# Cross-partition maximum of the attention keys moved from the Pool engine to a ones-matmul on TensorE, with its PSUM placement and semaphores

A Trainium2 kernel in raw Bass, reviewed for correctness before it was run.

## The reference

~~~python
import numpy as np
import jax
import jax.numpy as jnp
def _softmax(x, axis=-1):
    return jax.nn.softmax(x, axis=axis)
def _gelu(x):
    return jax.nn.gelu(x, approximate=True)
def _silu(x):
    return jax.nn.silu(x)
def _sigmoid(x):
    return jax.nn.sigmoid(x)
def _layernorm(x, axis=-1, eps=1e-05):
    m = jnp.mean(x, axis=axis, keepdims=True)
    v = jnp.var(x, axis=axis, keepdims=True)
    return (x - m) / jnp.sqrt(v + eps)
def _scatter_add(tgt, idx, src, axis=0):
    return tgt.at[idx].add(src)
def _segment_sum(src, seg, n):
    return jax.ops.segment_sum(src, seg, n)
kernel_name = 'mk_xattn_ffn_d1_seqx_r4_dfd509'
def setup_inputs(seed: int=0):
    np.random.seed(seed)
    _w = jnp.asarray
    def _rec_inputs():
        import jax
        import jax.numpy as jnp
        _rk = jax.random.key(seed)
        x = -7.109e-05 + 0.9999 * jax.random.normal(jax.random.fold_in(_rk, 1), (8, 256, 1024), jnp.float32)
        _lenS = 256 - jax.random.randint(jax.random.fold_in(_rk, 7), (8,), 0, max(1, 256 // 4) + 1, jnp.int32)
        _lenS2 = 256 - jax.random.randint(jax.random.fold_in(_rk, 8), (8,), 0, max(1, 256 // 4) + 1, jnp.int32)
        _ctx_4096P = jax.random.normal(jax.random.fold_in(_rk, 11), (8, 16, 1024), jnp.float32)
        _ctx_4096c = jax.random.dirichlet(jax.random.fold_in(_rk, 511), 0.3 * jnp.ones((16,), jnp.float32), (8, 256))
        _ctx_4096t = jnp.einsum('bsk,bkd->bsd', _ctx_4096c, _ctx_4096P)
        _ctx_4096t = _ctx_4096t * jax.lax.rsqrt(jnp.mean(jnp.square(_ctx_4096t)) + 1e-12) * 0.953939
        ctx_4096 = -2.6191e-05 + 0.999952 * (_ctx_4096t + 0.3 * jax.random.normal(jax.random.fold_in(_rk, 611), (8, 256, 1024), jnp.float32))
        return (x, ctx_4096)
    x, ctx_4096 = _rec_inputs()
    def _L0_xattn_setup():
        import jax, jax.numpy as jnp
        import numpy as np
        TEXT_DIM = 1024
        FEATURE_DIM = 1024
        def _xavier_uniform(key, shape):
            fan_in, fan_out = (shape[1], shape[0])
            limit = float(np.sqrt(6.0 / (fan_in + fan_out)))
            return jax.random.uniform(key, shape, jnp.float32, -limit, limit)
        key = jax.random.key(seed)
        k1, k2, k3, k4 = jax.random.split(key, 4)
        text = jax.random.normal(k1, (8, 512, TEXT_DIM), jnp.float32)
        features = jax.random.normal(k2, (8, 144, FEATURE_DIM), jnp.float32)
        Wq = _xavier_uniform(k3, (FEATURE_DIM, TEXT_DIM))
        bq = jnp.zeros((FEATURE_DIM,), jnp.float32)
        Wk = _xavier_uniform(k4, (FEATURE_DIM, FEATURE_DIM))
        bk = jnp.zeros((FEATURE_DIM,), jnp.float32)
        return {'text': text, 'features': features, 'Wq': Wq, 'bq': bq, 'Wk': Wk, 'bk': bk}
    _L0_xattn_all = _L0_xattn_setup()
    _L0_xattn_in = {k: v for k, v in _L0_xattn_all.items() if k in ('Wq', 'bq', 'Wk', 'bk')}
    del _L0_xattn_all
    def _L0_ffn_setup():
        import jax, jax.numpy as jnp
        import numpy as np
        BLOCK = 64
        NF4_CODE = jnp.array([-1.0, -0.6961928009986877, -0.5250730514526367, -0.39491748809814453, -0.28444138169288635, -0.18477343022823334, -0.09105003625154495, 0.0, 0.07958029955625534, 0.16093020141124725, 0.24611230194568634, 0.33791524171829224, 0.44070982933044434, 0.5626170039176941, 0.7229568362236023, 1.0], dtype=jnp.float32)
        def dequant_nf4(q, absmax, shape):
            w = NF4_CODE[q.reshape(-1)]
            w = w.reshape(-1, BLOCK) * absmax[:, None]
            return w.reshape(shape)
        key = jax.random.key(seed)
        ks = jax.random.split(key, 7)
        HD, M = (1024, 3584)
        nblk = HD * M // BLOCK
        x = jax.random.normal(ks[0], (2, 512, HD), dtype=jnp.float32)
        gate_q = jax.random.randint(ks[1], (M, HD), 0, 16, dtype=jnp.int32)
        up_q = jax.random.randint(ks[2], (M, HD), 0, 16, dtype=jnp.int32)
        down_q = jax.random.randint(ks[3], (HD, M), 0, 16, dtype=jnp.int32)
        gate_absmax = jax.random.uniform(ks[4], (nblk,), dtype=jnp.float32) * 0.05
        up_absmax = jax.random.uniform(ks[5], (nblk,), dtype=jnp.float32) * 0.05
        down_absmax = jax.random.uniform(ks[6], (nblk,), dtype=jnp.float32) * 0.05
        return {'x': x, 'gate_q': gate_q, 'gate_absmax': gate_absmax, 'up_q': up_q, 'up_absmax': up_absmax, 'down_q': down_q, 'down_absmax': down_absmax}
    _L0_ffn_all = _L0_ffn_setup()
    _L0_ffn_in = {k: v for k, v in _L0_ffn_all.items() if k in ('gate_q', 'gate_absmax', 'up_q', 'up_absmax', 'down_q', 'down_absmax')}
    del _L0_ffn_all
    return {'x': x, 'ctx_4096': ctx_4096, 'L0_xattn_Wq': _L0_xattn_in['Wq'], 'L0_xattn_bq': _L0_xattn_in['bq'], 'L0_xattn_Wk': _L0_xattn_in['Wk'], 'L0_xattn_bk': _L0_xattn_in['bk'], 'L0_ffn_gate_q': _L0_ffn_in['gate_q'], 'L0_ffn_gate_absmax': _L0_ffn_in['gate_absmax'], 'L0_ffn_up_q': _L0_ffn_in['up_q'], 'L0_ffn_up_absmax': _L0_ffn_in['up_absmax'], 'L0_ffn_down_q': _L0_ffn_in['down_q'], 'L0_ffn_down_absmax': _L0_ffn_in['down_absmax']}
def reference(x, ctx_4096, L0_xattn_Wq, L0_xattn_bq, L0_xattn_Wk, L0_xattn_bk, L0_ffn_gate_q, L0_ffn_gate_absmax, L0_ffn_up_q, L0_ffn_up_absmax, L0_ffn_down_q, L0_ffn_down_absmax):
    import jax
    import jax.numpy as jnp
    def _L0_xattn_ref(text, features, Wq, bq, Wk, bk):
        import jax, jax.numpy as jnp
        import numpy as np
        TEXT_DIM = 1024
        FEATURE_DIM = 1024
        def _xavier_uniform(key, shape):
            fan_in, fan_out = (shape[1], shape[0])
            limit = float(np.sqrt(6.0 / (fan_in + fan_out)))
            return jax.random.uniform(key, shape, jnp.float32, -limit, limit)
        Q = jnp.einsum('btx,dx->btd', text, Wq) + bq
        K = jnp.einsum('bpx,dx->bpd', features, Wk) + bk
        scale = 1.0 / jnp.sqrt(jnp.asarray(K.shape[-1], K.dtype))
        scores = jnp.einsum('btd,bpd->btp', Q, K) * scale
        attn = jax.nn.softmax(scores, axis=-1)
        attended = jnp.einsum('btp,bpd->btd', attn, features)
        return attended
    def _L0_ffn_ref(x, gate_q, gate_absmax, up_q, up_absmax, down_q, down_absmax):
        import jax, jax.numpy as jnp
        import numpy as np
        BLOCK = 64
        NF4_CODE = jnp.array([-1.0, -0.6961928009986877, -0.5250730514526367, -0.39491748809814453, -0.28444138169288635, -0.18477343022823334, -0.09105003625154495, 0.0, 0.07958029955625534, 0.16093020141124725, 0.24611230194568634, 0.33791524171829224, 0.44070982933044434, 0.5626170039176941, 0.7229568362236023, 1.0], dtype=jnp.float32)
        def dequant_nf4(q, absmax, shape):
            w = NF4_CODE[q.reshape(-1)]
            w = w.reshape(-1, BLOCK) * absmax[:, None]
            return w.reshape(shape)
        HD = x.shape[-1]
        M = gate_q.shape[0]
        Wg = dequant_nf4(gate_q, gate_absmax, (M, HD))
        Wu = dequant_nf4(up_q, up_absmax, (M, HD))
        Wd = dequant_nf4(down_q, down_absmax, (HD, M))
        g = jnp.einsum('bsh,mh->bsm', x, Wg)
        u = jnp.einsum('bsh,mh->bsm', x, Wu)
        h = jax.nn.silu(g) * u
        return jnp.einsum('bsm,hm->bsh', h, Wd)
    x = x + _L0_xattn_ref(_layernorm(x, axis=-1), ctx_4096, L0_xattn_Wq, L0_xattn_bq, L0_xattn_Wk, L0_xattn_bk)
    x = x + _L0_ffn_ref(_layernorm(x, axis=-1), L0_ffn_gate_q, L0_ffn_gate_absmax, L0_ffn_up_q, L0_ffn_up_absmax, L0_ffn_down_q, L0_ffn_down_absmax)
    return x
_drawn_inputs = setup_inputs
def setup_inputs(seed=0):
    import zlib
    import numpy as np
    out = dict(_drawn_inputs(seed))
    spreads = {'L0_xattn_bq': (0.0, 0.423), 'L0_xattn_bk': (0.0, 0.8)}
    factors = {}
    for name, (base, spread) in spreads.items():
        noise = np.random.default_rng([zlib.crc32(name.encode()), seed]).standard_normal(out[name].shape)
        drawn = base * np.exp(spread * noise) if base else spread * noise
        out[name] = jnp.asarray(drawn.astype(out[name].dtype))
    for name, factor in factors.items():
        out[name] = (out[name] * factor).astype(out[name].dtype)
    return out
~~~

## The kernel before

This version passed the check below.

Parts that the change does not touch are left out, as marked.

~~~python
from contextlib import ExitStack
import numpy as np
import concourse.bass as bass
from concourse import mybir
ALU = mybir.AluOpType
ACT = mybir.ActivationFunctionType
AX = mybir.AxisListType
F32 = mybir.dt.float32
F16 = mybir.dt.float16
BF16 = mybir.dt.bfloat16
I32 = mybir.dt.int32
P = 128
BANK = 512
BATCH, SEQ, DIM = 8, 256, 1024
HID = 3584
QBLOCK = 64
TOK = BATCH * SEQ
KT = DIM // P
NT = TOK // P
TB = SEQ // P
CH = HID // P
KB = DIM // QBLOCK
MB = HID // QBLOCK
EPS = 1e-5
SCORE_SCALE = float(DIM) ** -0.5
X_SCALE = 1024.0
W_SCALE = 1024.0
H_BOUND_SCALE = 2.0 ** -7
A_BOUND = 2.0 ** 15
W_BOUND = 2.0 ** 15
R_BOUND = 2.0 ** 15
K_BOUND = 2.0 ** 14
P_SCALE = 1024.0
TINY = 1e-15
RSQRT_SEED = 0x5F3759DF
NEWTON_STEPS = 3
ZERO_CODE = 7.0
FACTORS = [
# ... lines 39 to 44 left out
SQUARES = [(0, 0), (1, 0), (0, 1), (1, 1), (2, 0), (3, 0), (2, 1), (3, 1), (2, 2), (3, 2)]
READY = [max(n for n, (f, _) in enumerate(SQUARES) if f == i) + 1 for i in range(len(FACTORS))]
NF = len(FACTORS)
OPS = len(SQUARES)
STEPS = NF + 1
SQ_RING = 4
Q_RING, HALF_RING, SLOTS = 3, 5, 9
ROW_BANK, COL_BANK = 4, 3
PARTS = ((0, 0), (0, 1), (1, 0))
HALVES = DIM // BANK
PRODUCTS = 7
Y_RING = 4
NBLK = TOK // BANK
PAIRS = BATCH // 2
X2_SCALE = 512.0
T_RING = 4
T_PLACES = ((0, 8, 16, 24, 32, 40, 48), (96, 80, 56, 64, 72, 104, 88))
LATE = tuple((BATCH - 3, j) for j in (3, 5, 4, 6)) + tuple((BATCH - 2, j) for j in (3, 5, 0, 1, 2, 4, 6)) + tuple((BATCH - 1, j) for j in (0, 3, 5, 1, 2, 4, 6))
LATE_BANKS = (0, 1, 0, 1, 5, 1, 5, 1, 5, 1, 5, 1, 5, 7, 0, 7, 0, 7)
STORED = 7 * (BATCH - 3) + 3
LATE_SLOTS = 11
STAGES = CH
PIECES = 7
SPLIT_STEPS = 14
QUADRANTS = ((0, 0), (1, 0), (1, 1), (0, 1))
A11, A21, A22, A12, SUM_1, SUM_2, SUM_3, SUM_4 = range(8)
PIECE_BUF = (A11, SUM_1, SUM_2, A12, SUM_3, SUM_4, A22)
GATE_UP_UNITS = 4 * STAGES
GATE_UP_PIECES = PIECES * STAGES
DOWN_UNITS = HALVES * CH
FIRST_SLOTS = PIECES
SLOT_COUNT = 2 * PIECES * STAGES
CH_PAIRS = CH // 2
H_A11, H_A22, H_S1, H_A12, H_S3, H_S2, H_S4 = range(PRODUCTS)
FORM_HI_AT = {H_A11: 8, H_A22: 10, H_S1: 13, H_A12: 15, H_S3: 17, H_S2: 19, H_S4: 21}
FORM_SUM_AT = (12, 14, 16, 18)
P1, P5, P6, P2, P7, P3, P4 = range(PRODUCTS)
EVICTS = (P2, P7, P3, P4)
GROUP_FORM = (H_A11, H_A12, H_S4, H_S1, H_S2, H_S3, H_A22)
GROUP_QUAD = (0, 1, 2, 3, 3, 0, 1)
GROUP_SUM = (None, None, None, None, 0, 1, 2)
GROUP_OUT = (None, (0, 0), (0, 1), (1, 0), (0, 1), (1, 1), (1, 0))
FRESH_GROUPS, KEPT_GROUPS, ROW_GROUPS, PRE_GROUPS, PART_OF = (0, 2, 3), (2, 3), (1, 4, 5, 6), (4, 5, 6), {4: 2, 6: 3}
SAVED_IN_W = 2
CREDIT, FULL, FORMS_END = (9, 14), (35, 50), 9
DOWN_STEPS = PRODUCTS * CH_PAIRS
DOWN_SQ_RING = 6
ATTEND_PHASES = 10
HIDDEN_PHASE = ATTEND_PHASES * BATCH
DOWN_PHASE = HIDDEN_PHASE + SLOT_COUNT
# ... lines 95 to 172 left out
class Units:
    def __init__(self, nc, stack):
        def sb(name, shape, dt):
            return stack.enter_context(nc.sbuf_tensor(name, shape, dt))
        def sem(name):
            return stack.enter_context(nc.semaphore(name))
# ... lines 179 to 251 left out
def factor(nc, dve, un, t, u, i):
# ... lines 253 to 272 left out
    first = PIECES * (u // 4) if u < GATE_UP_UNITS else GATE_UP_PIECES + u - GATE_UP_UNITS
    wait(dve, un.s_wlo, last_piece_in(buf, first) + 1)
    wait(dve, un.s_add, 4 * min(u // 4, STAGES))
    nc.vector.scalar_tensor_tensor(out=un.w[:, buf, :].rearrange("p (b j) -> p b j", j=QBLOCK),
                                   in0=un.q[:, u % Q_RING, :].rearrange("p (b j) -> p b j", j=QBLOCK), scalar=-ZERO_CODE,
                                   in1=s, op0=ALU.add, op1=ALU.mult).then_inc(un.s_fac, 1)
def difference(nc, dve, un, t, v):
    dve.wait_ge(un.s_fac, STEPS * (GATE_UP_UNITS + v + 1))
    w = un.w[:, v % 4, :]
    nc.vector.tensor_tensor(w, w, t.saved[v - 3 * CH_PAIRS], ALU.subtract).then_inc(un.s_dif, 1)
def unit_done(eng, un, v):
    if v < 3 * CH_PAIRS:
# ... lines 285 to 287 left out
def combine(nc, dve, un, stage, out, left, right, op):
    wait(dve, un.s_wlo, last_piece_in(out, PIECES * stage) + 1)
    wait(dve, un.s_add, 4 * stage)
    nc.vector.tensor_tensor(un.w[:, out, :], un.w[:, left, :], un.w[:, right, :], op).then_inc(un.s_add, 1)
def piece_hi(nc, act, un, t, z):
# ... lines 293 to 298 left out
    else:
        unit_done(act, un, z - GATE_UP_PIECES)
    wait(act, un.s_turned[z % HALF_RING], 16 * (z // HALF_RING))
    nc.scalar.copy(un.halves[:, z % HALF_RING, 0, :], source_of(un, t, z)).then_inc(un.s_whi, 1)
def piece_hi_dve(nc, dve, un, t, z):
# ... lines 304 to 306 left out
def piece_lo(nc, dve, un, t, z):
    if high_on_dve(z):
        dve.wait_ge(un.s_dhi, highs_on(True, z))
    else:
        dve.wait_ge(un.s_whi, highs_on(False, z))
    nc.vector.scalar_tensor_tensor(out=un.halves[:, z % HALF_RING, 1, :], in0=source_of(un, t, z), scalar=1.0,
                                   in1=un.halves[:, z % HALF_RING, 0, :], op0=ALU.mult, op1=ALU.subtract).then_inc(un.s_wlo, 1)
def decode_dve(nc, dve, un, t):
    for stage in range(STAGES):
# ... lines 316 to 521 left out
PLAN = Plan()
SUM_AT = [4 * CH_PAIRS - 4 + n for n in range(3 * CH_PAIRS)]
# ... lines 524 to 532 left out
def xattn_ffn_kernel(nc, x, ctx, Wq, bq, Wk, bk, gate_q, gate_absmax, up_q, up_absmax, down_q, down_absmax, out, ys, xs, hs, yp):
    with ExitStack() as whole:
        def sb(name, shape, dt):
            return whole.enter_context(nc.sbuf_tensor(name, shape, dt))
        def sem(name):
            return whole.enter_context(nc.semaphore(name))
# ... lines 539 to 547 left out
        T = sb("T", [P, 112 * KB_16], F16)
# ... lines 549 to 562 left out
        t.ps = whole.enter_context(nc.psum_tensor("ps", [P, 8, BANK], F32))
# ... lines 564 to 605 left out
        t.s_tt = [sem(f"s_tt{i}") for i in range(T_RING)]
        t.s_ts = [sem(f"s_ts{i}") for i in range(T_RING)]
        t.s_yn, t.s_tadd, t.s_thi, t.s_tlo, t.s_tp, t.s_tph, t.s_tpl, t.s_mm, t.s_yscale, t.s_store = (
            sem(n) for n in ("s_yn", "s_tadd", "s_thi", "s_tlo", "s_tp", "s_tph", "s_tpl", "s_mm", "s_yscale", "s_store"))
        with ExitStack() as attn:
            def sba(name, shape, dt):
                return attn.enter_context(nc.sbuf_tensor(name, shape, dt))
            t.a_in = sba("a_in", [P, 1], F32)
            t.a_out = sba("a_out", [P, 1], F32)
            t.query_col = sba("query_col", [P, KT], F32)
            t.r_out = sba("r_out", [P, 1], F32)
            t.r_in = sba("r_in", [P, 1], F32)
            t.bias_dot = sba("bias_dot", [P, 1], F32)
            t.kmax = sba("kmax", [P, 1], F32)
            t.kall = sba("kall", [P, 1], F32)
            t.stats = sba("stats2", [P, TB, 2, 6], F32)
            t.mv2 = sba("mv2", [P, TB, 2], F32)
            t.rstd2, t.shift2, t.guess2, t.var2 = (sba(n, [P, TB], F32) for n in ("rstd2", "shift2", "guess2", "var2"))
            prepare(nc, t, un)
            streams = Shared()
            streams.dve = Stream(decode_dve(nc, nc.vector, un, t), PLAN.dve)
            streams.act = Stream(decode_act(nc, nc.scalar, un, t), PLAN.act)
            then = feed_forward(nc, t, un, streams, attn)
            first = attend(nc, t, un, streams, then, attn)
            with nc.Block() as block:
                @block.sync
                def _(sp):
                    first.sync(sp)
                    then.sync(sp)
                @block.gpsimd
                def _(pool):
# ... lines 637 to 650 left out
def prepare(nc, t, un):
    with ExitStack() as st:
        def sb(name, shape, dt):
            return st.enter_context(nc.sbuf_tensor(name, shape, dt))
        def sem(name):
            return st.enter_context(nc.semaphore(name))
        ps = t.ps
        BANKS = [COL_BANK, *range(ROW_BANK, ROW_BANK + HALVES)]
        BANKS += [i for i in range(KT) if i not in BANKS]
        XQ = 4
        EARLY_SUMS = 4
        SPLITS_FIRST = 6
        BY_BANK, BIAS_AT = 2, 6
        bqk = sb("bqk", [P, 2, KT], F32)
        prod = sb("prod", [P, KT], F32)
        bsum = sb("bsum", [P, 1], F32)
        ones = sb("ones", [P, P], F32)
        xsum = sb("xsum", [P, NT], F32)
        xdev = sb("xdev", [P, NT], F32)
        minus_mean = sb("minus_mean", [P, NT], F32)
        w_in = sb("w_in", [P, 2], F32)
        Sg = sb("Sg", [P, CH], F32)
        Su = sb("Su", [P, CH], F32)
        Rs = sb("Rs", [P, CH], F32)
        wmax = sb("wmax", [P, 3, KT], F32)
        top = sb("top", [P, 5], F32)
        topall = sb("topall", [P, 5], F32)
        rtop = sb("rtop", [P, 4], F32)
        spare = un.wS[:, :, :, :, :].rearrange("p s a k m -> p (s a k m)")
        sums = spare[:, 4 * BANK:12 * BANK].bitcast(F32).rearrange("p (m d) -> p m d", m=2)
        dump = spare[:, 12 * BANK:14 * BANK].bitcast(BF16)
        sd_rows = spare[:, 14 * BANK:14 * BANK + 2 * KT * MB].bitcast(F32).rearrange("p (k b) -> p k b", k=KT)
# ... lines 683 to 710 left out
        with nc.Block() as block:
            @block.sync
            def _(sp):
# ... lines 714 to 732 left out
                sp.wait_ge(s_split_used, 3)
                sp.dma_start(t.keys[:, :, :], t.ctx_t[0]).then_inc(s_keys, 16)
            @block.scalar
            def _(act):
                act.dma_start(bqk[:, 0, :], t.bq.rearrange("(k p) -> p k", p=P),
                              allow_slow_non_contiguous=True).then_inc(s_b, 16)
                act.dma_start(bqk[:, 1, :], t.bk.rearrange("(k p) -> p k", p=P),
                              allow_slow_non_contiguous=True).then_inc(s_b, 16)
                def x_sum(i):
                    if i % (NT // XQ) == 0:
                        act.wait_ge(s_x[i * XQ // NT], 16 if i < NT // 2 else 64)
                    wait(act, s_xsum, i)
                    nc.scalar.activation(dump[:, :], x_tile(i), ACT.Identity, accum_out=xsum[:, i:i + 1]).then_inc(s_xsum, 1)
                def x_square(i):
# ... lines 747 to 757 left out
                for k in range(KT):
                    wait(act, s_split_lo, k)
                    wait(act, s_rows, k)
                    nc.scalar.activation(wq16(k)[:, 0, :], wq(k), ACT.Copy, scale=w_in[:, 0:1])
                    nc.scalar.activation(wk16(k)[:, 0, :], wk(k)[:, BANK:DIM], ACT.Copy, scale=w_in[:, 1:2]).then_inc(s_split_hi, 1)
# ... lines 763 to 774 left out
            def _(pool):
                nc.gpsimd.memset(t.ident[:, :], 0.0).then_inc(s_id, 1)
                nc.gpsimd.memset(ones[:, :], 1.0).then_inc(s_id, 1)
                pool.wait_ge(s_id, 2)
                nc.gpsimd.affine_select(out=t.ident[:, :], in_=t.ident[:, :], compare_op=ALU.not_equal, fill=1.0, base=0,
                                        pattern=[[-1, P]], channel_multiplier=1).then_inc(s_id, 1)
                pool.wait_ge(s_top, 1)
                nc.gpsimd.partition_all_reduce(topall[:, 2:5], top[:, 2:5], P, bass.bass_isa.ReduceOp.max).then_inc(s_topall, 1)
                pool.wait_ge(s_top, 2)
                nc.gpsimd.partition_all_reduce(topall[:, 0:2], top[:, 0:2], P, bass.bass_isa.ReduceOp.max).then_inc(s_topall, 1)
                pool.wait_ge(s_kmax, 1)
                nc.gpsimd.partition_all_reduce(t.kall[:, :], t.kmax[:, :], P, bass.bass_isa.ReduceOp.max)
            @block.tensor
# ... lines 788 to 826 left out
            def _(dve):
# ... lines 828 to 832 left out
                def lo_parts(h, scale):
                    for n, i in enumerate(BANKS):
                        dve.wait_ge(s_ahi, h * KT + n + 1)
                        cols = slice(h * BANK, (h + 1) * BANK)
                        nc.vector.scalar_tensor_tensor(out=t.A[:, 1, i, cols], in0=ps[:, i, :], scalar=scale,
                                                       in1=t.A[:, 0, i, cols], op0=ALU.mult, op1=ALU.subtract).then_inc(s_alo, 1)
                def bias_sums(k):
                    for j, row in enumerate((wq(k), wk(k))):
# ... lines 841 to 846 left out
                def unit_scales():
# ... lines 848 to 858 left out
                    link(nc.vector.tensor_reduce(top[:, 1:2], sd_rows[:, :, :], axis=AX.XY, op=ALU.max, apply_absolute_value=True))
                    nc.vector.tensor_scalar(top[:, 1:2], top[:, 1:2], TINY, None, ALU.max).then_inc(s_top, 1)
                def down_scales():
                    dve.wait_ge(s_topall, 2)
# ... lines 863 to 883 left out
                nc.vector.tensor_reduce(top[:, 4:5], bqk[:, 0, :], axis=AX.X, op=ALU.max, apply_absolute_value=True)
                nc.vector.tensor_scalar(top[:, 2:4], top[:, 2:4], TINY, None, ALU.max).then_inc(s_top, 1)
                bias_sums(0)
                dve.wait_ge(s_topall, 1)
# ... lines 888 to 912 left out
                link(nc.vector.tensor_tensor(prod[:, :], bqk[:, 0, :], bqk[:, 1, :], ALU.mult))
                nc.vector.reduce_sum(bsum[:, :], prod[:, :], axis=AX.X).then_inc(s_sums, 1)
                dve.wait_ge(s_keys, 16)
                nc.vector.tensor_reduce(t.kmax[:, :], t.keys[:, :, :], axis=AX.XY, op=ALU.max,
                                        apply_absolute_value=True).then_inc(s_kmax, 1)
                dve.wait_ge(s_xdev, NT)
                link(nc.vector.tensor_scalar(t.mv[:, :, 1], xdev[:, :], 1.0 / DIM, None, ALU.mult))
# ... lines 920 to 933 left out
def y_scales(nc, dve, t, b, link):
    wait(dve, t.s_yn, TB * b)
    for i in range(TB):
        last = nc.vector.bn_aggr(t.mv2[:, i, :], t.stats[:, i, :, :].rearrange("p a b -> p (a b)"))
# ... lines 938 to 942 left out
def y_normalise(nc, act, t, b, i):
    act.wait_ge(t.s_yscale, b + 1)
    wait(act, t.s_tlo, min(PIECES * b, STORED))
    wait(act, t.s_tp, sum(row < b for row, _ in LATE))
    nc.scalar.activation(t.yn[:, i].rearrange("p h d -> p (h d)"), y_rows(t, b)[:, i, :], ACT.Identity,
                         scale=t.rstd2[:, i:i + 1], bias=t.shift2[:, i:i + 1]).then_inc(t.s_yn, 1)
def t_sum(nc, pool, t, b, n):
    pool.wait_ge(t.s_yn, TB * (b + 1))
    B11, B21, B12, B22 = (t.yn[:, i, h, :] for i in range(TB) for h in range(HALVES))
    if n == 0:
        nc.gpsimd.tensor_tensor(t.tb[:, 0, :], B12, B11, ALU.subtract).then_inc(t.s_tadd, 1)
    elif n == 1:
        pool.wait_ge(t.s_tadd, 4 * b + 1)
        nc.gpsimd.tensor_tensor(t.tb[:, 1, :], B22, t.tb[:, 0, :], ALU.subtract).then_inc(t.s_tadd, 1)
    elif n == 2:
        nc.gpsimd.tensor_tensor(B12, B22, B12, ALU.subtract).then_inc(t.s_tadd, 1)
    else:
        pool.wait_ge(t.s_tadd, 4 * b + 2)
        nc.gpsimd.tensor_tensor(t.tb[:, 2, :], B21, t.tb[:, 1, :], ALU.subtract).then_inc(t.s_tadd, 1)
def t_rows(t, j):
    return (t.yn[:, 0, 0, :], t.tb[:, 0, :], t.tb[:, 1, :], t.yn[:, 0, 1, :], t.yn[:, 1, 0, :], t.yn[:, 1, 1, :], t.tb[:, 2, :])[j]
# ... lines 964 to 968 left out
def t_hi(nc, act, t, b, j):
    n = PIECES * b + j
    t_rows_due(act, t, b, j)
    wait(act, t.s_tt[n % T_RING], 16 * (n // T_RING))
    nc.scalar.copy(t.t16[:, n % T_RING, 0, :], t_rows(t, j)).then_inc(t.s_thi, 1)
def t_lo(nc, dve, t, b, j):
    n = PIECES * b + j
    dve.wait_ge(t.s_thi, n + 1)
    nc.vector.scalar_tensor_tensor(out=t.t16[:, n % T_RING, 1, :], in0=t_rows(t, j), scalar=1.0, in1=t.t16[:, n % T_RING, 0, :],
                                   op0=ALU.mult, op1=ALU.subtract).then_inc(t.s_tlo, 1)
def t_turn(nc, sp, t, b, j):
    n = PIECES * b + j
    sp.wait_ge(t.s_tlo, n + 1)
    wait(sp, t.s_ts[n % T_RING], 16 * (n // T_RING))
    sp.dma_start(t.tst[:, n % T_RING].rearrange("p a k m -> p (a k) m"), t.t16[:, n % T_RING].rearrange("p a d -> p (a d)"), transpose=True).then_inc(t.s_tt[n % T_RING], 16)
def t_turned(eng, t, n):
    eng.wait_ge(t.s_tt[n % T_RING], ring_count(n, T_RING))
# ... lines 986 to 991 left out
def t_load(nc, pool, t, side, j):
    batches = [b for b in range(PAIRS * side, PAIRS * (side + 1)) if (b, j) not in LATE]
    for b in batches:
        t_stored(pool, t, PIECES * b + j)
    nc.gpsimd.dma_start(t.T[side][j][:, 0:len(batches), :], t.xs[j, :, batches[0]:batches[-1] + 1, :]).then_inc(t.s_T[side][j], 16)
def late_turn(nc, pe, t, m):
    b, j = LATE[m]
# ... lines 999 to 1008 left out
    nc.scalar.copy(t.Tp[1][j][:, b - PAIRS, 0], t.ps[:, LATE_BANKS[m], :].rearrange("p (k t) -> p k t", k=4)).then_inc(t.s_tph, 1)
def late_lo(nc, dve, t, m):
    b, j = LATE[m]
    dve.wait_ge(t.s_tph, m + 1)
    nc.vector.tensor_tensor(t.Tp[1][j][:, b - PAIRS, 1], t.ps[:, LATE_BANKS[m], :].rearrange("p (k t) -> p k t", k=4),
                            t.Tp[1][j][:, b - PAIRS, 0], ALU.subtract).then_inc(t.s_tpl, 1)
def attend(nc, t, un, streams, then, st):
    def sb(name, shape, dt):
        return st.enter_context(nc.sbuf_tensor(name, shape, dt))
    def sem(name):
        return st.enter_context(nc.semaphore(name + "_a"))
    ps, ident = t.ps, t.ident
    keys, xn, kmax, kall = t.keys, t.xn, t.kmax, t.kall
    keys16, keysT, xnT, R32, RT, probs, probsT, dump = t.keys16, t.keysT, t.xnT, t.R32, t.RT, t.probs, t.probsT, t.dump
    R_RING, R_BANKS = 4, (2, 3, 6, 7)
    rk, k_in, spare = (sb(n, [P, 1], F32) for n in ("rk", "k_in", "spare"))
    score_out, exp_out, att_out = (sb(n, [P, 2], F32) for n in ("score_out", "exp_out", "att_out"))
    dots = sb("dots", [P, 2, TB], F32)
    sums = sb("sums", [P, TB], F32)
    rsum = sb("rsum", [P, 2, TB], F32)
    mx, row, top, neg = (sb(n, [P, TB], F32) for n in ("mx", "row", "top_s", "neg"))
    s_xr = [sem(f"s_xr{i}") for i in range(TB)]
    s_xf, s_keys = sem("s_xf"), sem("s_keys")
    s_kmax, s_kall, s_kin, s_khi, s_klo, s_kturned, s_rlo, s_ptlo, s_out = (
        sem(n) for n in ("s_kmax", "s_kall", "s_kin", "s_khi", "s_klo", "s_kturned", "s_rlo", "s_ptlo", "s_attout"))
    s_xn, s_dot, s_t, s_xhi, s_xlo, s_r, s_rev, s_scores, s_neg, s_probs = (
        sem(n) for n in ("s_xn", "s_dot", "s_t", "s_xhi", "s_xlo", "s_r", "s_rev", "s_scores", "s_neg", "s_probs"))
    s_pt, s_ptev, s_att, s_y, s_bn, s_bias, s_self = (
        sem(n) for n in ("s_pt", "s_ptev", "s_att", "s_y", "s_bn", "s_bias", "s_self"))
    XG = TB * HALVES
    ATT = TB * HALVES
    LAST_ATT_BANKS = (6, 7, 3, 6)
    KEYS_HI_AT = (2, 3)
    PROBS_AT = 1
    LAST = BATCH - 1
    def x_feed(b):
        return t.yr[:, b if b < 4 else 2]
    def x_group(b, g):
        i, h = g // HALVES, g % HALVES
        cols = slice(h * BANK, (h + 1) * BANK)
        return xn[:, i, cols], [xnT[:, part, 4 * h:4 * h + 4, i * P:(i + 1) * P] for part in range(2)]
    def x_bank(b, g):
        return (0, 1, R_BANKS[0], R_BANKS[2])[g] if b == 0 else g % 2
    def r_bank(o):
        return ps[:, R_BANKS[o % len(R_BANKS)], 0:SEQ]
    def score_bank(i):
        return ps[:, 4 + i, 0:SEQ]
    def att_bank(b, n):
        return ps[:, (R_BANKS if b < LAST else LAST_ATT_BANKS)[n], :]
    def sync(sp):
        def units_due(*phases):
            for phase in phases:
                for z in PLAN.turns.get(phase, ()):
                    turn_piece(nc, sp, un, t, z)
                for u in PLAN.loads.get(phase, ()):
                    load_unit(nc, sp, un, t, u)
        def t_next(b, j):
            n = PIECES * b + j
            t_turn(nc, sp, t, b, j)
            if n >= 2:
                t_store(nc, sp, t, n - 2)
        def turn_keys(b, part):
            sp.wait_ge(s_klo if part else s_khi, TB * (b + 1))
            if part == 0:
                wait(sp, s_scores, TB * b)
            for i in range(TB):
                sp.dma_start(keysT[:, part, i, :, :], keys16[:, b % 2, part, i, :], transpose=True).then_inc(s_kturned, 16)
        def store_y(b):
            sp.wait_ge(s_y, ATT * (b + 1))
            sp.dma_start(t.ys[:, TB * b:TB * (b + 1), :], y_rows(t, b)[:, :, :]).then_inc(t.s_store, 16)
        def step(b):
# ... lines 1080 to 1087 left out
            if b < LAST:
                sp.wait_ge(s_klo, TB * (b + 1))
                sp.dma_start(keys[:, :, :], t.ctx_t[b + 1]).then_inc(s_keys, 16)
            units_due(base + 5, base + 6)
            if b >= 2:
# ... lines 1093 to 1110 left out
            if b > 0:
                store_y(b - 1)
            if b >= 2 and more:
                t_next(c, 3)
            units_due(base + 9)
            if b >= 2 and more:
                t_next(c, 4)
        for u in range(Q_RING):
            load_unit(nc, sp, un, t, u)
        for b in range(BATCH):
            step(b)
        for n in range(STORED - 2, STORED):
            t_store(nc, sp, t, n)
        store_y(LAST)
    def gpsimd(pool):
        def reduce_max(b):
            pool.wait_ge(s_kmax, b)
            nc.gpsimd.tensor_tensor(spare[:, :], kmax[:, :], kmax[:, :], ALU.subtract)
            nc.gpsimd.partition_all_reduce(kall[:, :], kmax[:, :], P, bass.bass_isa.ReduceOp.max).then_inc(s_kall, 1)
        def step(b):
            for o in range(KT):
                pool.wait_ge(s_rev, KT * b + o + 1)
                if b == LAST and o == KT - 1:
                    t_load(nc, pool, t, 0, 0)
                nc.gpsimd.tensor_tensor(RT[:, 1, o, :], R32[:, o % R_RING, :], RT[:, 0, o, :], ALU.subtract).then_inc(s_rlo, 1)
                if b >= 2 and o >= 5:
                    t_sum(nc, pool, t, b - 2, o - 5)
            if b >= 2:
                t_sum(nc, pool, t, b - 2, 3)
            if b < LAST:
                reduce_max(b + 1)
        for b in range(BATCH):
            step(b)
        t_turned(pool, t, STORED - 1)
        for j in range(1, 5):
            t_load(nc, pool, t, 0, j)
        pool.wait_ge(s_scores, TB * BATCH)
        t_load(nc, pool, t, 0, 5)
        t_load(nc, pool, t, 0, 6)
        pool.wait_ge(s_klo, TB * BATCH)
        pool.wait_ge(t.s_store, 16 * (LAST - 1))
        t_load(nc, pool, t, 1, 3)
        pool.wait_ge(s_xn, TB * LAST)
        t_load(nc, pool, t, 1, 4)
        t_load(nc, pool, t, 1, 5)
        pool.wait_ge(s_att, ATT * LAST)
# ... lines 1157 to 1165 left out
        t_load(nc, pool, t, 1, 2)
        for n in range(4):
            t_sum(nc, pool, t, LAST, n)
    def tensor(pe):
        def turn(bank, src):
            for k in range(4):
                last = nc.tensor.transpose(ps[:, bank, k * P:(k + 1) * P], src[:, k * P:(k + 1) * P], ident[:, :])
            last.then_inc(s_t, 1)
        def turn_probs(b):
            pe.wait_ge(s_probs, TB * (b + 1))
            for k in range(TB):
                for i in range(TB):
                    last = nc.tensor.transpose(ps[:, 4, (k * TB + i) * P:(k * TB + i + 1) * P],
                                               probs[:, i, k * P:(k + 1) * P], ident[:, :])
            last.then_inc(s_pt, 1)
        def attended(b, n):
            if n == 0:
                pe.wait_ge(s_ptlo, b + 1)
                pe.wait_ge(s_klo, TB * (b + 1))
            i, h = n // HALVES, n % HALVES
            if b < LAST:
                pe.wait_ge(s_rev, KT * (b + 1) + KT - ATT + n + 1)
            elif n == ATT - 1:
                pe.wait_ge(s_y, ATT * b + 1)
            todo = [(k, a, c) for k in range(TB) for a, c in PARTS]
            for m, (k, a, c) in enumerate(todo):
                last = nc.tensor.matmul(att_bank(b, n), probsT[:, a, k, i * P:(i + 1) * P],
                                        keys16[:, b % 2, c, k, h * BANK:(h + 1) * BANK],
                                        start=m == 0, stop=m == len(todo) - 1)
            last.then_inc(s_att, 1)
        def turn_x(b, g):
            if b > 0:
                pe.wait_ge(s_xn, TB * (b - 1) + g // HALVES + 1)
# ... lines 1199 to 1201 left out
        def step(b):
            more = b < LAST
            pe.wait_ge(s_xlo, XG * (b + 1))
            for o in range(KT):
                if o < len(R_BANKS):
                    wait(pe, s_y, ATT * (b - 2) + o + 1)
                else:
                    pe.wait_ge(s_rev, KT * b + o - len(R_BANKS) + 1)
                if b == 0 and o == 1:
                    pe.wait_ge(s_bias, 1)
                for k in range(KT):
                    for j, (a, c) in enumerate(PARTS):
                        last = nc.tensor.matmul(r_bank(o), t.A[:, a, k, o * P:(o + 1) * P], xnT[:, c, k, :],
                                                start=k == 0 and j == 0, stop=k == KT - 1 and j == len(PARTS) - 1)
                last.then_inc(s_r, 1)
                if o == PROBS_AT and b > 0:
                    turn_probs(b - 1)
            if more:
                turn_x(b + 1, 0)
            else:
                late_turn(nc, pe, t, 0)
            if b > 0:
                attended(b - 1, 0)
                attended(b - 1, 1)
            if more:
                turn_x(b + 1, 1)
            else:
                late_turn(nc, pe, t, 1)
            if b > 0:
                attended(b - 1, 2)
                attended(b - 1, 3)
            if more:
                turn_x(b + 1, 2)
            else:
                late_turn(nc, pe, t, 2)
            pe.wait_ge(s_kturned, 16 * 2 * TB * (b + 1))
            if b > 0:
                pe.wait_ge(s_ptlo, b)
            for i in range(TB):
                for k in range(KT):
                    if i == 0:
                        pe.wait_ge(s_rlo, KT * b + k + 1)
                    for j, (a, c) in enumerate(PARTS):
                        last = nc.tensor.matmul(score_bank(i), RT[:, a, k, i * P:(i + 1) * P], keysT[:, c, :, k, :],
# ... lines 1246 to 1272 left out
    def scalar(act):
# ... lines 1274 to 1284 left out
        def keys_hi(b, i):
            act.wait_ge(s_kin, b + 1)
            nc.scalar.activation(keys16[:, b % 2, 0, i, :], keys[:, i, :], ACT.Copy, scale=k_in[:, 0:1]).then_inc(s_khi, 1)
        def exponents(b, i):
            act.wait_ge(s_neg, TB * b + i + 1)
            nc.scalar.activation(probs[:, i, :], score_bank(i), ACT.Exp, bias=neg[:, i:i + 1],
                                 scale=exp_out[:, b % 2:b % 2 + 1], accum_out=sums[:, i:i + 1]).then_inc(s_probs, 1)
        def late_places_due(m):
            if m == 0:
                act.wait_ge(t.s_store, 16 * (LAST - 1))
            if m == 1:
                act.wait_ge(s_klo, TB * BATCH)
            if m == 3:
                act.wait_ge(s_att, ATT * LAST)
# ... lines 1299 to 1309 left out
        def step(b):
# ... lines 1311 to 1314 left out
            for o in range(KT):
                act.wait_ge(s_r, KT * b + o + 1)
                wait(act, s_rlo, KT * b + o - R_RING + 1)
                nc.scalar.activation(R32[:, o % R_RING, :], r_bank(o), ACT.Identity, scale=t.a_out[:, 0:1],
                                     bias=t.query_col[:, o:o + 1])
# ... lines 1320 to 1387 left out
    def vector(dve):
# ... lines 1389 to 1393 left out
        def bias_dots(b):
            for i in range(TB):
                if b > 0:
                    dve.wait_ge(s_xn, TB * (b - 1) + i + 1)
                wait(dve, s_dot, TB * b + i)
                nc.vector.tensor_tensor_reduce(out=dump[:, :], in0=xn[:, i, :], in1=t.key_row[:, :], scale=1.0, scalar=0.0,
                                               op0=ALU.mult, op1=ALU.add,
                                               accum_out=dots[:, b % 2, i:i + 1]).then_inc(s_dot, 1)
        def x_lo(b, g):
            hi, lo = x_group(b, g)[1]
            dve.wait_ge(s_xhi, XG * b + g + 1)
            nc.vector.tensor_tensor(lo, ps[:, x_bank(b, g), :].rearrange("p (k t) -> p k t", k=4), hi,
                                    ALU.subtract).then_inc(s_xlo, 1)
        def key_max(b):
            dve.wait_ge(s_keys, 16 * b)
            nc.vector.tensor_reduce(kmax[:, :], keys[:, :, :], axis=AX.XY, op=ALU.max,
                                    apply_absolute_value=True).then_inc(s_kmax, 1)
        def key_scales(b):
            col = slice(b % 2, b % 2 + 1)
            wait(dve, s_kall, b)
            link(nc.vector.tensor_scalar(kall[:, :], kall[:, :], TINY, None, ALU.max))
            link(nc.vector.reciprocal(rk[:, :], kall[:, :]))
            nc.vector.tensor_scalar(k_in[:, :], rk[:, :], K_BOUND, None, ALU.mult).then_inc(s_kin, 1)
            nc.vector.tensor_scalar(score_out[:, col], kall[:, :], t.r_out[:, :], 1.0 / K_BOUND, ALU.mult, ALU.mult)
            nc.vector.tensor_scalar(exp_out[:, col], kall[:, :], t.r_out[:, :], SCORE_SCALE / K_BOUND, ALU.mult, ALU.mult)
            nc.vector.tensor_scalar(att_out[:, col], kall[:, :], 1.0 / (K_BOUND * P_SCALE), None, ALU.mult).then_inc(s_out, 1)
        def keys_lo(b, i):
            dve.wait_ge(s_khi, TB * b + i + 1)
            nc.vector.scalar_tensor_tensor(out=keys16[:, b % 2, 1, i, :], in0=keys[:, i, :], scalar=k_in[:, 0:1],
                                           in1=keys16[:, b % 2, 0, i, :], op0=ALU.mult, op1=ALU.subtract).then_inc(s_klo, 1)
        def probs_lo(b):
            dve.wait_ge(s_ptev, b + 1)
            nc.vector.scalar_tensor_tensor(out=probsT[:, 1, :, :].rearrange("p k t -> p (k t)"), in0=ps[:, 4, :], scalar=P_SCALE,
                                           in1=probsT[:, 0, :, :].rearrange("p k t -> p (k t)"),
                                           op0=ALU.mult, op1=ALU.subtract).then_inc(s_ptlo, 1)
        def shift_of(b, i):
            parity = b % 2
# ... lines 1431 to 1438 left out
        def row_sums(b):
            parity = b % 2
            wait(dve, s_y, ATT * b)
            for i in range(TB):
                dve.wait_ge(s_probs, TB * b + i + 1)
# ... lines 1444 to 1460 left out
        def step(b):
# ... lines 1462 to 1507 left out
            dve.wait_ge(s_dot, TB * (b + 1))
            dve.wait_ge(s_out, b + 1)
            shift_of(b, 0)
            if old and more:
# ... lines 1512 to 1555 left out
def feed_forward(nc, t, un, streams, st):
    def sem(name):
        return st.enter_context(nc.semaphore(name + "_f"))
    ps, s_mm = t.ps, t.s_mm
    X, Y, Z, V = 0, 2, 4, 6
    EVICT_BANK = {P2: X, P7: V, P3: Z, P4: Y}
    EVICT_PLACE = {P2: (0, 0), P7: (1, 1), P3: (0, 1), P4: (1, 0)}
    HST_RING, H_RING = 4, len(t.h_in)
    EARLY_H = 4
    Q_AHEAD, ROWS_AT, Y_AT = 3, 1, 3
    BANKS = 8
    FORM_BUF = {H_A11: 0, H_A22: 1, H_S1: 1, H_A12: 3, H_S3: 2, H_S2: 0, H_S4: 3}
    SUM_FORMS = (H_S1, H_S3, H_S2, H_S4)
    LAST_IN_BUF = (H_S2, H_S2, H_S3, H_S4)
    FORMS = PRODUCTS * CH
    W_TMP = 4
    LAST = BATCH - 1
# ... lines 1573 to 1607 left out
    def sync(sp):
# ... lines 1609 to 1653 left out
        for i in range(2):
            sp.wait_ge(s_st[i], 16 * BANKS * 3)
    def gpsimd(pool):
        def loads_due(phase):
            for u in PLAN.loads.get(phase, ()):
                if u >= PLAN.early_loads:
                    load_unit(nc, pool, un, t, u)
        def stores_due(k):
            for pair, form, side in forms_at(k, 2):
                n = form_number(pair, form, side)
                pool.wait_ge(s_hlo, n + 1)
                nc.gpsimd.dma_start(t.hs[form, pair, :, side, :], t.hst[:, n % HST_RING].rearrange("p a d -> p (a d)")).then_inc(s_hst[n % HST_RING], 16)
        def load_h(m):
            if m < DOWN_STEPS:
# ... lines 1668 to 1671 left out
                for side in range(2):
                    n = form_number(pair, form, side)
                    pool.wait_ge(s_hst[n % HST_RING], ring_count(n, HST_RING))
                nc.gpsimd.dma_start(t.h_in[m % H_RING].rearrange("p n a d -> p n (a d)"), t.hs[form, pair]).then_inc(s_hl[m % H_RING], 16)
        for k in range(SLOT_COUNT):
            stores_due(k)
# ... lines 1678 to 1726 left out
    def first_gate(pe):
        freed(pe, 0, P2, 0)
    def tensor(pe):
        for k in range(LATE_SLOTS, SLOT_COUNT):
            slot(pe, k)
# ... lines 1732 to 1755 left out
    def copied(act, k):
# ... lines 1757 to 1762 left out
        elif product == P5:
            act.wait_ge(s_mm, k + 1)
            wait(act, s_v, 2 * (stage - 1) + side + 1)
            nc.scalar.copy(t.p5[:, side, :], ps[:, Z + side, :]).then_inc(s_p5, 1)
        elif stage % 2 == 0 and product in EVICTS:
# ... lines 1768 to 1931 left out
_INS = ["x", "ctx_4096", "L0_xattn_Wq", "L0_xattn_bq", "L0_xattn_Wk", "L0_xattn_bk", "L0_ffn_gate_q",
        "L0_ffn_gate_absmax", "L0_ffn_up_q", "L0_ffn_up_absmax", "L0_ffn_down_q", "L0_ffn_down_absmax"]
def kernel(**inputs):
# ... lines 1935 to 1938 left out
    for name in _INS:
        a = np.ascontiguousarray(inputs[name])
        arrays[f"in_{name}"] = a
        args.append(nc.dram_tensor(f"in_{name}", a.shape, mybir.dt.from_np(a.dtype), kind="ExternalInput").ap())
    args.append(nc.dram_tensor("out_0", (BATCH, SEQ, DIM), F32, kind="ExternalOutput").ap())
    args.append(nc.dram_tensor("keep_y", (P, NT, DIM), F32).ap())
    args.append(nc.dram_tensor("keep_x", (PIECES, P, BATCH, 2 * BANK), F16).ap())
    args.append(nc.dram_tensor("keep_h", (PRODUCTS, CH_PAIRS, P, 2, 2 * BANK), F16).ap())
    args.append(nc.dram_tensor("keep_p", (len(KEPT_GROUPS), P, NT // 2, BANK), F32).ap())
# ... lines 1948 to 1951 left out
~~~

## The change

The change takes the per-batch `partition_all_reduce` of the key maximum off the Pool engine. DVE multiplies the identity by the per-partition maximum to make a diagonal matrix, and TensorE multiplies it by an all-ones matrix so that every partition receives all 128 maxima. DVE then reduces that row out of PSUM into `kall`. The row uses the upper half of an R bank, whose R products fill only 256 of 512 columns, and `ones` is kept alive after `prepare` for the matmul.

~~~diff
--- before.py
+++ after.py
@@ -617,8 +617,9 @@
             t.r_in = sba("r_in", [P, 1], F32)
             t.bias_dot = sba("bias_dot", [P, 1], F32)
             t.kmax = sba("kmax", [P, 1], F32)
             t.kall = sba("kall", [P, 1], F32)
+            t.ones = sba("ones", [P, P], F32)
             t.stats = sba("stats2", [P, TB, 2, 6], F32)
             t.mv2 = sba("mv2", [P, TB, 2], F32)
             t.rstd2, t.shift2, t.guess2, t.var2 = (sba(n, [P, TB], F32) for n in ("rstd2", "shift2", "guess2", "var2"))
             prepare(nc, t, un)
@@ -663,9 +664,9 @@
         BY_BANK, BIAS_AT = 2, 6
         bqk = sb("bqk", [P, 2, KT], F32)
         prod = sb("prod", [P, KT], F32)
         bsum = sb("bsum", [P, 1], F32)
-        ones = sb("ones", [P, P], F32)
+        ones = t.ones
         xsum = sb("xsum", [P, NT], F32)
         xdev = sb("xdev", [P, NT], F32)
         minus_mean = sb("minus_mean", [P, NT], F32)
         w_in = sb("w_in", [P, 2], F32)
@@ -1020,18 +1021,19 @@
     ps, ident = t.ps, t.ident
     keys, xn, kmax, kall = t.keys, t.xn, t.kmax, t.kall
     keys16, keysT, xnT, R32, RT, probs, probsT, dump = t.keys16, t.keysT, t.xnT, t.R32, t.RT, t.probs, t.probsT, t.dump
     R_RING, R_BANKS = 4, (2, 3, 6, 7)
-    rk, k_in, spare = (sb(n, [P, 1], F32) for n in ("rk", "k_in", "spare"))
+    rk, k_in = (sb(n, [P, 1], F32) for n in ("rk", "k_in"))
+    kdiag = sb("kdiag", [P, P], F32)
     score_out, exp_out, att_out = (sb(n, [P, 2], F32) for n in ("score_out", "exp_out", "att_out"))
     dots = sb("dots", [P, 2, TB], F32)
     sums = sb("sums", [P, TB], F32)
     rsum = sb("rsum", [P, 2, TB], F32)
     mx, row, top, neg = (sb(n, [P, TB], F32) for n in ("mx", "row", "top_s", "neg"))
     s_xr = [sem(f"s_xr{i}") for i in range(TB)]
     s_xf, s_keys = sem("s_xf"), sem("s_keys")
-    s_kmax, s_kall, s_kin, s_khi, s_klo, s_kturned, s_rlo, s_ptlo, s_out = (
-        sem(n) for n in ("s_kmax", "s_kall", "s_kin", "s_khi", "s_klo", "s_kturned", "s_rlo", "s_ptlo", "s_attout"))
+    s_kdiag, s_kspread, s_kin, s_khi, s_klo, s_kturned, s_rlo, s_ptlo, s_out = (
+        sem(n) for n in ("s_kdiag", "s_kspread", "s_kin", "s_khi", "s_klo", "s_kturned", "s_rlo", "s_ptlo", "s_attout"))
     s_xn, s_dot, s_t, s_xhi, s_xlo, s_r, s_rev, s_scores, s_neg, s_probs = (
         sem(n) for n in ("s_xn", "s_dot", "s_t", "s_xhi", "s_xlo", "s_r", "s_rev", "s_scores", "s_neg", "s_probs"))
     s_pt, s_ptev, s_att, s_y, s_bn, s_bias, s_self = (
         sem(n) for n in ("s_pt", "s_ptev", "s_att", "s_y", "s_bn", "s_bias", "s_self"))
@@ -1048,8 +1050,10 @@
         cols = slice(h * BANK, (h + 1) * BANK)
         return xn[:, i, cols], [xnT[:, part, 4 * h:4 * h + 4, i * P:(i + 1) * P] for part in range(2)]
     def x_bank(b, g):
         return (0, 1, R_BANKS[0], R_BANKS[2])[g] if b == 0 else g % 2
+    def spread_place():
+        return ps[:, R_BANKS[0], SEQ:SEQ + P]
     def r_bank(o):
         return ps[:, R_BANKS[o % len(R_BANKS)], 0:SEQ]
     def score_bank(i):
         return ps[:, 4 + i, 0:SEQ]
@@ -1122,12 +1126,8 @@
         for n in range(STORED - 2, STORED):
             t_store(nc, sp, t, n)
         store_y(LAST)
     def gpsimd(pool):
-        def reduce_max(b):
-            pool.wait_ge(s_kmax, b)
-            nc.gpsimd.tensor_tensor(spare[:, :], kmax[:, :], kmax[:, :], ALU.subtract)
-            nc.gpsimd.partition_all_reduce(kall[:, :], kmax[:, :], P, bass.bass_isa.ReduceOp.max).then_inc(s_kall, 1)
         def step(b):
             for o in range(KT):
                 pool.wait_ge(s_rev, KT * b + o + 1)
                 if b == LAST and o == KT - 1:
@@ -1136,10 +1136,8 @@
                 if b >= 2 and o >= 5:
                     t_sum(nc, pool, t, b - 2, o - 5)
             if b >= 2:
                 t_sum(nc, pool, t, b - 2, 3)
-            if b < LAST:
-                reduce_max(b + 1)
         for b in range(BATCH):
             step(b)
         t_turned(pool, t, STORED - 1)
         for j in range(1, 5):
@@ -1177,10 +1175,15 @@
                 for i in range(TB):
                     last = nc.tensor.transpose(ps[:, 4, (k * TB + i) * P:(k * TB + i + 1) * P],
                                                probs[:, i, k * P:(k + 1) * P], ident[:, :])
             last.then_inc(s_pt, 1)
+        def spread_max(b):
+            pe.wait_ge(s_kdiag, b)
+            nc.tensor.matmul(spread_place(), t.ones[:, :], kdiag[:, :], start=True, stop=True).then_inc(s_kspread, 1)
         def attended(b, n):
             if n == 0:
+                if b < LAST:
+                    pe.wait_ge(s_kin, b + 2)
                 pe.wait_ge(s_ptlo, b + 1)
                 pe.wait_ge(s_klo, TB * (b + 1))
             i, h = n // HALVES, n % HALVES
             if b < LAST:
@@ -1213,8 +1216,10 @@
                     for j, (a, c) in enumerate(PARTS):
                         last = nc.tensor.matmul(r_bank(o), t.A[:, a, k, o * P:(o + 1) * P], xnT[:, c, k, :],
                                                 start=k == 0 and j == 0, stop=k == KT - 1 and j == len(PARTS) - 1)
                 last.then_inc(s_r, 1)
+                if o == 0 and b > 0:
+                    spread_max(b)
                 if o == PROBS_AT and b > 0:
                     turn_probs(b - 1)
             if more:
                 turn_x(b + 1, 0)
@@ -1405,13 +1410,16 @@
             nc.vector.tensor_tensor(lo, ps[:, x_bank(b, g), :].rearrange("p (k t) -> p k t", k=4), hi,
                                     ALU.subtract).then_inc(s_xlo, 1)
         def key_max(b):
             dve.wait_ge(s_keys, 16 * b)
-            nc.vector.tensor_reduce(kmax[:, :], keys[:, :, :], axis=AX.XY, op=ALU.max,
-                                    apply_absolute_value=True).then_inc(s_kmax, 1)
+            link(nc.vector.tensor_reduce(kmax[:, :], keys[:, :, :], axis=AX.XY, op=ALU.max, apply_absolute_value=True))
+            dve.wait_ge(s_kin, b)
+            nc.vector.tensor_scalar(kdiag[:, :], ident[:, :], kmax[:, 0:1], None, ALU.mult).then_inc(s_kdiag, 1)
         def key_scales(b):
             col = slice(b % 2, b % 2 + 1)
-            wait(dve, s_kall, b)
+            if b > 0:
+                dve.wait_ge(s_kspread, b)
+                link(nc.vector.reduce_max(kall[:, :], spread_place(), AX.X))
             link(nc.vector.tensor_scalar(kall[:, :], kall[:, :], TINY, None, ALU.max))
             link(nc.vector.reciprocal(rk[:, :], kall[:, :]))
             nc.vector.tensor_scalar(k_in[:, :], rk[:, :], K_BOUND, None, ALU.mult).then_inc(s_kin, 1)
             nc.vector.tensor_scalar(score_out[:, col], kall[:, :], t.r_out[:, :], 1.0 / K_BOUND, ALU.mult, ALU.mult)
~~~

## The check

The check is the build for the chip, then a run in the instruction-level simulator with its race detector on. The run must end, and the outputs must be finite and agree with the reference within bounds. The ways it can end:

A. it passes
B. a data race: two accesses to the same memory (SBUF, PSUM or DRAM) that nothing orders, a PSUM bank conflict among them
C. a semaphore race: a wait that different increments can meet, or an increment or clear that is not ordered with a wait and can change what the wait sees
D. deadlock or hang: instructions wait on each other for ever, whether the build finds the cycle, the simulator stops, or the run times out
E. NaN or inf turns up in an output or on the way
F. wrong values: finite, but they differ from the reference by more than the check allows
G. a read of memory that was never written or still holds another tile's data, or an access out of bounds
H. the build refuses the kernel: no space, an operand or instruction that the hardware rules do not allow, or a check of the builder such as low-precision accumulation
I. the chip stops the program with an error

## The review, before the run

**Arithmetic.** `kdiag` is `ident` times `kmax[:, 0:1]`. With all-ones weights, output row m, column n is `kmax[n]`, so `reduce_max` over 128 columns gives every partition the global maximum. All values are finite and non-negative. Batch 0 still uses the `kall` made in `prepare`. Safe.

**`kdiag` and `kmax`.** The reduce into `kmax` is linked before `tensor_scalar` reads it. PE waits `s_kdiag >= b`. The rewrite for batch b follows `dve.wait_ge(s_kin, b)`. That means `key_scales(b-1)` has run and had already waited `s_kspread` for b-1, so PE has finished reading the old diagonal. Safe.

**Counts.** `key_max` serves b = 1..7, so `s_kdiag` reaches 7. `spread_max` runs in steps 1..7, so `s_kspread` reaches 7. `attended(b-1, 0)` in step b waits `s_kin >= b+1`, which `key_scales(b)` supplies. The call for the last batch skips the wait, and `LAST_ATT_BANKS` does not include bank 2. Safe.

**Overwriting of the spread columns.** They are bank 2, columns 256..383.
- `r_bank(0)` and `r_bank(4)` use columns 0..255, so no bytes overlap.
- `att_bank(b-1, 0)` overwrites the whole bank, but only after the `s_kin` wait.
- The older `att_bank(b-2, 0)` read is covered by the `s_y` wait at o = 0.
- `start=True` clears only written-bits, and the o = 0 group has stopped by then.

By address everything is ordered.

**Ordering by bank.** This is the weak place. In step b PE ends the o = 0 group in bank 2 with `last.then_inc(s_r, 1)` and at once calls `spread_max(b)`. That call waits only for `s_kdiag`, whose diagonal depends on batch b's keys and not on ACT's evacuation. The same `s_r` increment releases ACT, which runs `activation(R32..., r_bank(o), ...)` on bank 2, columns 0..255, all partitions. So a PE write and an ACT read meet in one bank and all quadrants. No `s_rev >= KT * b + 1` wait stands between them.

The Trainium skill's PSUM page says that a TensorE write and a ScalarE read in the same bank and quadrant collide even at disjoint columns. It also says the hardware neither stalls nor arbitrates.

A second unordered pair follows. DVE's `reduce_max(kall, spread_place(), AX.X)` reads bank 2, while PE at o = 4 writes `r_bank(4)`, also bank 2, after waiting only `s_rev >= KT * b + 1`. The `s_kin` wait comes later, in `attended`. DVE's read can also meet ACT's read of `r_bank(0)`.

The surrounding code otherwise gives each bank to one engine at a time. R products and scores use half a bank each rather than sharing. `x_lo`, `probs_lo` and `late_lo` wait for ACT before reading the same bank.

**Deadlock.** `key_scales(b)` now needs PE to finish R group 0 of step b, which needs all of `s_xlo` for b. If DVE reached `key_scales(b)` before the last `x_lo(b, 3)`, it would hang. The DVE step order is left out, so this stays open. ACT's `keys_hi` at o = 2 and 3 comes after group 0, so it makes no cycle.

**Space.** `ones` moves 512 bytes from `prepare`'s temporaries to the outer scope, so `prepare`'s peak is unchanged. The attend scope now also holds `ones` and `kdiag`, 1024 bytes in all. Its shown temporaries besides these are far smaller than `prepare`'s, so its peak should not pass `prepare`'s. The semaphore count is unchanged.

**Pool.** Dropping `reduce_max` removes only that work and `spare`; the remaining Pool waits do not use `s_kall`.

The least trusted place is `spread_max(b)` directly after the o = 0 group in `r_bank(0)`'s bank.

A 0.18, B 0.65, C 0.02, D 0.08, E 0.01, F 0.02, G 0.01, H 0.02, I 0.01

Forecast: B.

## The result

The version failed with a data race.

~~~text
PsumBankConflict: PSUM bank conflict (core 0): Activation READ(ps) and the earlier PE WRITE(ps) both use PSUM bank 2, partitions 0-31, and nothing orders them: the earlier instruction is PE instruction #564 and engine Activation is only synchronized with PE instructions through #563. Two engines may not access one 2048-byte PSUM bank within the same 32-partition quadrant at the same time, reads included and whether or not their bytes overlap (here partitions 0-127 on PE and 0-127 on Activation): the bank is one single-ported RAM per partition and the hardware does not arbitrate. On trn2 the NEFF runs to completion and NRT reports TRAINIUM_NC_ERROR_TYPE_PSUM_COLLISION (NRT_EXEC_COMPLETED_WITH_ERR, code 1004), a colliding read can return corrupted data and a colliding Activation or DVE write is mostly dropped; measured for every pairing of a PE write, an Activation read or write and a DVE read or write in one block, clean across quadrants and across banks. Order the two with a semaphore wait, or put them on different banks. (neuron-cc's scheduler fences such pairs, in a pass concourse does not run; Tile serializes the accesses to each PSUM bank.)
Prior Instruction I-3918 :  PE Matmult wait:S[s_kdiag_a]>=1 out=[dt.float32@ps_set+1280:[[4096, 128], [1, 128]]] in=[dt.float32@kdiag_set:[[128, 128], [1, 128]], dt.float32@ones_set:[[128, 128], [1, 128]]] start_tensor_calc=True stop_tensor_calc=True tile_size=(128, 128) tile_position=(0, 0)  update:S[s_kspread_a]++1
Current Instruction I-14168 : ACT Activation wait:S[s_rlo_a]>=5 out=[dt.float32@tail_set+4096:[[11264, 128], [1, 256]]] in=[dt.float32@ps_set+1024:[[4096, 128], [1, 256]], dt.float32@query_col_set:[[8, 128], [1, 1]], dt.float32@a_out_set:[[1, 128], [1, 1]], 0] func=ActivationFunctionType.Identity 
~~~

## The repair

A later version passed the same check. Against the failing version:

~~~diff
--- before.py
+++ after.py
@@ -1046,19 +1046,19 @@
     def x_feed(b):
         return t.yr[:, b if b < 4 else 2]
     def x_group(b, g):
         i, h = g // HALVES, g % HALVES
         cols = slice(h * BANK, (h + 1) * BANK)
         return xn[:, i, cols], [xnT[:, part, 4 * h:4 * h + 4, i * P:(i + 1) * P] for part in range(2)]
     def x_bank(b, g):
         return (0, 1, R_BANKS[0], R_BANKS[2])[g] if b == 0 else g % 2
     def spread_place():
-        return ps[:, R_BANKS[0], SEQ:SEQ + P]
+        return ps[:, 0, 0:P]
     def r_bank(o):
         return ps[:, R_BANKS[o % len(R_BANKS)], 0:SEQ]
     def score_bank(i):
         return ps[:, 4 + i, 0:SEQ]
     def att_bank(b, n):
         return ps[:, (R_BANKS if b < LAST else LAST_ATT_BANKS)[n], :]
     def sync(sp):
         def units_due(*phases):
             for phase in phases:
@@ -1175,20 +1175,18 @@
                 for i in range(TB):
                     last = nc.tensor.transpose(ps[:, 4, (k * TB + i) * P:(k * TB + i + 1) * P],
                                                probs[:, i, k * P:(k + 1) * P], ident[:, :])
             last.then_inc(s_pt, 1)
         def spread_max(b):
             pe.wait_ge(s_kdiag, b)
             nc.tensor.matmul(spread_place(), t.ones[:, :], kdiag[:, :], start=True, stop=True).then_inc(s_kspread, 1)
         def attended(b, n):
             if n == 0:
-                if b < LAST:
-                    pe.wait_ge(s_kin, b + 2)
                 pe.wait_ge(s_ptlo, b + 1)
                 pe.wait_ge(s_klo, TB * (b + 1))
             i, h = n // HALVES, n % HALVES
             if b < LAST:
                 pe.wait_ge(s_rev, KT * (b + 1) + KT - ATT + n + 1)
             elif n == ATT - 1:
                 pe.wait_ge(s_y, ATT * b + 1)
             todo = [(k, a, c) for k in range(TB) for a, c in PARTS]
             for m, (k, a, c) in enumerate(todo):
@@ -1215,18 +1213,19 @@
                 for k in range(KT):
                     for j, (a, c) in enumerate(PARTS):
                         last = nc.tensor.matmul(r_bank(o), t.A[:, a, k, o * P:(o + 1) * P], xnT[:, c, k, :],
                                                 start=k == 0 and j == 0, stop=k == KT - 1 and j == len(PARTS) - 1)
                 last.then_inc(s_r, 1)
                 if o == 0 and b > 0:
                     spread_max(b)
                 if o == PROBS_AT and b > 0:
                     turn_probs(b - 1)
+            pe.wait_ge(s_kin, b + 1)
             if more:
                 turn_x(b + 1, 0)
             else:
                 late_turn(nc, pe, t, 0)
             if b > 0:
                 attended(b - 1, 0)
                 attended(b - 1, 1)
             if more:
                 turn_x(b + 1, 1)
~~~

## Which parts matter

Each of these was run through the same check:

- only the part of the repair at lines 1055 to 1055 (from `return ps[:, R_BANKS[0], SEQ:SEQ + P]`) of the failing version: passed the check
- only the part of the repair at lines 1184 to 1185 (from `if b < LAST:`) of the failing version: failed with a data race, as before
- only the part of the repair at lines 1224 to 1224 (from `if more:`) of the failing version: failed with a data race, as before

## Why

**The fault.** Three lines cause it:
- `return ps[:, R_BANKS[0], SEQ:SEQ + P]` puts the spread row in bank 2, beside the R product of o = 0.
- `if o == 0 and b > 0:` calls `spread_max(b)` directly after `last.then_inc(s_r, 1)`.
- `pe.wait_ge(s_kdiag, b)` is the only wait between that group and the spread matmul.

**The order of events.** The message gives the trip.
- The PE matmul waits `s_kdiag_a` >= 1, so it is `spread_max(1)`. Its output offset, 1280, is 2 × 512 + 256: bank 2, column 256.
- The Activation waits `s_rlo_a` >= 5. `wait(act, s_rlo, KT * b + o - R_RING + 1)` gives 8 + 0 - 4 + 1 = 5 at b = 1, o = 0. Its input offset, 1024, is bank 2, column 0.

PE ends group 0 of step 1 and raises `s_r` to 9. This satisfies `act.wait_ge(s_r, KT * b + o + 1)`, so ACT may read `r_bank(0)`.

PE's next matmul is the spread. It needs only the diagonal, which does not depend on ACT's read. ACT is therefore synchronized with PE through #563, which fits the last matmul of group 0, and the spread is #564. Columns 0..255 and 256..383 do not overlap, but the rule is per bank and quadrant.

**What removes it.** The run of parts decides. Changing line 1055 alone to `return ps[:, 0, 0:P]` passed. Bank 0 is not in `R_BANKS`, so the R products and ACT's reads of them never meet the spread.

Bank 0 is also free at that point. Its last shown user before the spread in step b is `turn_x(b, 2)` from the step before, since `x_bank` gives g % 2 for b > 0. `pe.wait_ge(s_xlo, XG * (b + 1))` has already waited for all four `x_lo` of that batch, and each of those waited for `s_xhi`.

So this is a cure and does not merely silence the check: the two engines now use different banks. It also removes a second suspect pair that the message does not report. In the failing version DVE reads the spread in bank 2, while PE at o = 4 writes `r_bank(4)` in bank 2; its wait at that o is `s_rev` >= KT * b + 1, which stands for ACT's o = 0 and not for DVE's read. DVE's order is left out, and no run reported that pair by itself.

**What has nothing to do with it.** Removing the `s_kin` wait from `attended` failed alone, as before. Adding `pe.wait_ge(s_kin, b + 1)` after the o loop also failed alone, since PE issues the spread long before that line. These two lines move the "spread has been read" wait. With bank 0 the next writer is `turn_x(b + 1, 0)` or `late_turn(nc, pe, t, 0)`, whose bank is 0, and the new line orders DVE's `reduce_max` before either of them.

**What stays open.** The one-line version passed without that new line, so something else already orders DVE's read before the next write of bank 0. A likely path is PE's `s_rev` wait at o = 7, for ACT's o = 3, behind `keys_hi` at o = 2, which waits `s_kin`. The ACT lines that would show this are left out. Keeping bank 2 and adding an `s_rev` wait before the spread was not run, and it would not by itself cover the o = 4 write.

## On a chip

It would do harm on a chip whenever the two overlap in time: the Trainium skill's PSUM page reports that a TensorE write and a ScalarE read in one bank and quadrant raise `PSUM_COLLISION` even at disjoint columns, end with status 1004, and mostly give the reader wrong data. Here that data would be `R32`, which feeds the scores. How often the two overlap on silicon is not shown.

## The review in hindsight

The review was right. The step that decided it was to leave the byte ranges, found ordered, and ask the question again by bank. It set `last.then_inc(s_r, 1)`, which frees ACT to read `r_bank(0)`, against `pe.wait_ge(s_kdiag, b)`, which is all that holds the spread, and saw that no `s_rev` wait stands between them. The tool names exactly this pair.

Two of its other points can now be placed. The DVE pairs in bank 2 look unordered in the shown lines, but DVE's order is left out and the message names one conflict alone, so no run confirms them. The deadlock left open at 0.08 is closed by the passing runs, one of which differs from the failing version in line 1055 alone. The repaired version still issues `spread_max(b)` after o = 0, leaves DVE's order unchanged, and passed.

## What to carry to other kernels

When a change puts a new result in the unused columns of a PSUM bank, check the bank and quadrant and not the byte range: list every engine that touches the bank until the result has been read, reads included, and find the wait between each pair. A producer's increment that frees a reader of a bank also makes that producer's next write to the same bank a suspect. A bank idle in that window, shown by a wait already in the code, is the simpler home, and its next user must then be ordered after the read.
